# A change to a kernel

A Trainium2 kernel in raw Bass. Each change is traced through the code before it is run; then its result is given, and at the end why.

## The reference

~~~python
import numpy as np
import jax
import jax.numpy as jnp
def _softmax(x, axis=-1):
    return jax.nn.softmax(x, axis=axis)
def _gelu(x):
    return jax.nn.gelu(x, approximate=True)
def _silu(x):
    return jax.nn.silu(x)
def _sigmoid(x):
    return jax.nn.sigmoid(x)
def _layernorm(x, axis=-1, eps=1e-05):
    m = jnp.mean(x, axis=axis, keepdims=True)
    v = jnp.var(x, axis=axis, keepdims=True)
    return (x - m) / jnp.sqrt(v + eps)
def _scatter_add(tgt, idx, src, axis=0):
    return tgt.at[idx].add(src)
def _segment_sum(src, seg, n):
    return jax.ops.segment_sum(src, seg, n)
kernel_name = 'mk_rec_standalone_d1_rec_r8_596371'
def setup_inputs(seed: int=0):
    np.random.seed(seed)
    _w = jnp.asarray
    def _rec_inputs():
        import jax
        import jax.numpy as jnp
        _rk = jax.random.key(seed)
        r_state = -0.000928989 + 1.00043 * jax.random.normal(jax.random.fold_in(_rk, 1), (2048, 256), jnp.float32)
        r_token = jax.random.randint(jax.random.fold_in(_rk, 2), (2048,), 49, 31986, jnp.int32)
        return (r_state, r_token)
    r_state, r_token = _rec_inputs()
    def _L0_rec_setup():
        import jax, jax.numpy as jnp
        import numpy as np
        VOCAB = 4000
        HIDDEN = 256
        NLAYERS = 6
        BATCH = 512
        key = jax.random.key(seed)
        k1, k2, k3, k4 = jax.random.split(key, 4)
        state = jax.random.normal(k1, (BATCH, HIDDEN), dtype=jnp.float32)
        token = jax.random.randint(k2, (BATCH,), 0, VOCAB, dtype=jnp.int32)
        ih = jax.random.normal(k3, (NLAYERS, VOCAB, HIDDEN), dtype=jnp.float32) * 0.02
        hh = jax.random.normal(k4, (NLAYERS, HIDDEN, HIDDEN), dtype=jnp.float32) * 0.02
        return {'state': state, 'token': token, 'ih': ih, 'hh': hh}
    _L0_rec_all = _L0_rec_setup()
    _L0_rec_in = {k: v for k, v in _L0_rec_all.items() if k in ('ih', 'hh')}
    del _L0_rec_all
    return {'r_state': r_state, 'r_token': r_token, 'L0_rec_ih': _L0_rec_in['ih'], 'L0_rec_hh': _L0_rec_in['hh']}
def reference(r_state, r_token, L0_rec_ih, L0_rec_hh):
    import jax
    import jax.numpy as jnp
    def _L0_rec_ref(state, token, ih, hh):
        import jax, jax.numpy as jnp
        import numpy as np
        VOCAB = 4000
        HIDDEN = 256
        NLAYERS = 6
        BATCH = 512
        n_layers = ih.shape[0]
        for i in range(n_layers):
            gate = ih[i][token]
            state = jnp.tanh(state + jnp.matmul(state, hh[i]) * gate)
        return state
    y = _L0_rec_ref(r_state, r_token, L0_rec_ih, L0_rec_hh)
    return y
_drawn_inputs = setup_inputs
def setup_inputs(seed=0):
    import zlib
    import numpy as np
    out = dict(_drawn_inputs(seed))
    spreads = {}
    factors = {'L0_rec_ih': 3.854, 'L0_rec_hh': 3.835}
    for name, (base, spread) in spreads.items():
        noise = np.random.default_rng([zlib.crc32(name.encode()), seed]).standard_normal(out[name].shape)
        drawn = base * np.exp(spread * noise) if base else spread * noise
        out[name] = jnp.asarray(drawn.astype(out[name].dtype))
    for name, factor in factors.items():
        out[name] = (out[name] * factor).astype(out[name].dtype)
    return out
~~~

## The kernel

This version passes the check below.

~~~python
import concourse.bass as bass
from concourse import mybir
from contextlib import ExitStack
def gated_recurrence(nc, token, state_cols, state_rows, weights, gate_rows, out):
    fp32, fp16 = mybir.dt.float32, mybir.dt.float16
    i32, u32 = mybir.dt.int32, mybir.dt.uint32
    ALU = mybir.AluOpType
    ACT = mybir.ActivationFunctionType
    P = 128
    ROWS = token.shape[0]
    LAYERS, _, KC, HID = weights.shape
    VOCAB = gate_rows.shape[0] - (P - 1)
    TILES = ROWS // P
    PAIR = 2
    PAIRS = TILES // PAIR
    LAST = LAYERS - 1
    SPLIT = LAYERS - 1
    order = [(l, q) for l in range(LAYERS) for q in range(PAIRS)]
    at = {lq: i for i, lq in enumerate(order)}
    STEPS = len(order)
    END = STEPS - 1
    DMA_PAIRS = (1, 3, 5, 7)
    LAST_TURN = (LAST - 1, PAIRS - 1)
    TURN_LAG = 3
    HEAD_LAG, HEAD_ROWS_LAG = 3, 1
    REST_LAG, REST_ROWS_LAG = 4, 2
    LAST_ON_DVE = (3, 5, 7)
    WHOLE = 3
    ACT_FILLS = {-1: (4, 7, 10), 1: (12,), 3: (14,)}
    DVE_FILLS = {-1: (3, 5, 6, 8, 9), 0: (11,), 2: (13,), 3: (15,)}
    GROUPS = ((0, 1), (1, SPLIT))
    SUMS_AT = {0: 0, 2: 1, 3: 2, 4: 3, 5: 4}
    TOTALS_AT = {3: 0, 9: 1}
    HEADS_AT = {3: 0, 12: 1, 20: 2, 28: 3, 36: 4}
    RESTS_AT = {4: 0, 13: 1, 21: 2, 29: 3, 37: 4}
    WARM = 9
    TOP = 14
    STATE_SCALE = float(2 ** 15)
    MANTISSA, BIAS = 23, 127
    INDEX_STEPS, SCALE_STEPS = 3, 4
    LOAD_LAG = 3
    PRODUCTS, TURNED, COPIES = 3, 2, 2
    def by_dma(i):
        return order[i][0] < LAST and order[i][1] in DMA_PAIRS and order[i] != LAST_TURN
    def by_pe(i):
        return order[i][0] < LAST and not by_dma(i)
    def on_pool(i):
        layer, q = order[i]
        return layer > 0 and not (layer == LAST and q in LAST_ON_DVE)
    def pe_turns(i):
        return sum(by_pe(n) for n in range(i + 1))
    def dma_turns(i):
        return sum(by_dma(n) for n in range(i + 1))
    def pool_adds(i):
        return sum(on_pool(n) for n in range(i + 1))
    def vector_adds(i):
        return i + 1 - pool_adds(i)
    def landed(l, q):
        return 16 * (l + 1)
    def cuts(i):
        return [slice(j, j + 1) for j in range(PAIR)] if i == END else [slice(0, PAIR)]
    with ExitStack() as ctx:
        def sb(name, shape, dt):
            return ctx.enter_context(nc.sbuf_tensor(name, shape, dt))
        def ps(name, shape, dt):
            return ctx.enter_context(nc.psum_tensor(name, shape, dt))
        def sem(name):
            return ctx.enter_context(nc.semaphore(name))
        state = sb("state", [P, TILES, HID], fp32)
        first_cols = sb("first_cols", [P, PAIRS, KC, PAIR * P], fp32)
        split_cols = sb("split_cols", [P, PAIRS, 2, PAIR, KC, P], fp16)
        split_rows = sb("split_rows", [P, PAIRS, 2, PAIR, HID], fp16)
        gates = sb("gates", [P, TILES, LAYERS, HID], fp32)
        last_row = sb("last_row", [P, LAYERS * HID], fp32)
        sums = sb("sums", [P, PAIRS, PAIR, HID], fp32)
        w_full = sb("w_full", [P, LAYERS, KC * HID], fp32)
        w_head = sb("w_head", [P, SPLIT, KC * HID], fp16)
        w_rest = sb("w_rest", [P, SPLIT, KC * HID], fp16)
        w_abs = sb("w_abs", [P, KC * HID], fp32)
        w_sum = sb("w_sum", [P, SPLIT], fp32)
        w_total = sb("w_total", [P, SPLIT], fp32)
        w_expo = sb("w_expo", [P, SPLIT], i32)
        w_up = sb("w_up", [P, SPLIT], i32)
        w_down = sb("w_down", [P, SPLIT], i32)
        ones = sb("ones", [P, P], fp32)
        ident = sb("ident", [P, P], fp32)
        tok = sb("tok", [P, TILES], i32)
        wrap = sb("wrap", [P, TILES], fp32)
        tok_wrapped = sb("tok_wrapped", [P, TILES], fp32)
        index = sb("index", [P, TILES], u32)
        limit = sb("limit", [P, 1], i32)
        limit_f = sb("limit_f", [P, 1], fp32)
        products = [ps(f"products{n}", [P, PAIR, HID], fp32) for n in range(PRODUCTS)]
        turned = [ps(f"turned{n}", [P, PAIR, KC, P], fp32) for n in range(TURNED)]
        copies = [ps(f"copies{n}", [P, PAIR, HID], fp32) for n in range(COPIES)]
        spare = ps("spare", [P, PAIR, HID], fp32)
        tok_in = sem("tok_in")
        last_in = sem("last_in")
        w_in = [sem(f"w_in{l}") for l in range(LAYERS)]
        cols_in = [sem(f"cols_in{q}") for q in range(PAIRS)]
        rows_in = [sem(f"rows_in{q}") for q in range(PAIRS)]
        gates_in = [sem(f"gates_in{q}") for q in range(PAIRS)]
        act_filled = sem("act_filled")
        vector_filled = sem("vector_filled")
        ident_zero = sem("ident_zero")
        ident_ready = sem("ident_ready")
        limit_ready = sem("limit_ready")
        ones_ready = sem("ones_ready")
        index_steps = sem("index_steps")
        scale_steps = sem("scale_steps")
        w_sum_ready = sem("w_sum_ready")
        total_ready = sem("total_ready")
        w_head_ready = sem("w_head_ready")
        w_rest_ready = sem("w_rest_ready")
        product_ready = sem("product_ready")
        gated_ready = sem("gated_ready")
        vector_added = sem("vector_added")
        pool_added = sem("pool_added")
        state_ready = sem("state_ready")
        turned_ready = sem("turned_ready")
        turned_in = [sem(f"turned_in{q}") for q in range(PAIRS)]
        copy_ready = sem("copy_ready")
        head_ready = sem("head_ready")
        rest_ready = sem("rest_ready")
        head_rows_ready = sem("head_rows_ready")
        rest_rows_ready = sem("rest_rows_ready")
        stored = sem("stored")
        def pair_rows(t, q):
            return t[:, PAIR * q:PAIR * (q + 1), :]
        def product_bank(i, cut):
            return spare if cut.stop - cut.start < PAIR and cut.start > 0 else products[i % PRODUCTS]
        def turned_bank(i):
            return turned[(pe_turns(i) - 1) % TURNED]
        def copy_bank(i):
            return copies[(dma_turns(i) - 1) % COPIES]
        block = ctx.enter_context(nc.Block())
        @block.sync
        def _(sp):
            def load_cols(q):
                sp.dma_start(first_cols[:, q].rearrange("p c r -> p (c r)"),
                             state_cols[q].rearrange("k c r -> k (c r)")).then_inc(cols_in[q], 16)
            def load_rows(q):
                sp.dma_start(pair_rows(state, q), pair_rows(state_rows, q)).then_inc(rows_in[q], 16)
            def load_weights(l):
                sp.dma_start(w_full[:, l], weights[l].rearrange("p c n -> p (c n)")).then_inc(w_in[l], 16)
            sp.dma_start(tok[:, :], token.rearrange("(p t) -> p t", t=TILES)).then_inc(tok_in, 16)
            sp.dma_start(last_row[:, :], gate_rows[VOCAB - 1:]).then_inc(last_in, 16)
            load_cols(0)
            load_weights(0)
            load_cols(1)
            load_rows(0)
            for i in range(STEPS):
                if i + 2 < PAIRS:
                    sp.wait_ge(product_ready, i + 1)
                    load_cols(i + 2)
                    load_rows(i + 1)
                    if i == 0:
                        load_weights(1)
                    elif i <= 2:
                        load_weights(2 * i)
                        load_weights(2 * i + 1)
                elif i + 2 == PAIRS:
                    load_rows(i + 1)
                if i >= LOAD_LAG and by_dma(i - LOAD_LAG):
                    q = order[i - LOAD_LAG][1]
                    sp.wait_ge(rest_rows_ready, dma_turns(i - LOAD_LAG))
                    sp.dma_start_transpose(split_cols[:, q].rearrange("p s j k r -> p (s j k) r"),
                                           split_rows[:, q].rearrange("p s j n -> p (s j n)")).then_inc(turned_in[q], 16)
            out_v = out.rearrange("(p t) h -> p t h", t=TILES)
            stores = 0
            for i in range(STEPS):
                layer, q = order[i]
                if layer == LAST:
                    for n, cut in enumerate(cuts(i)):
                        stores += 1
                        sp.wait_ge(state_ready, i + 1 + n)
                        sp.dma_start(pair_rows(out_v, q)[:, cut], pair_rows(state, q)[:, cut]).then_inc(stored, 16)
            sp.wait_ge(stored, 16 * stores)
        @block.gpsimd
        def _(pool):
            nc.gpsimd.iota(limit[:, :], pattern=[[0, 1]], base=VOCAB - 1, channel_multiplier=1).then_inc(limit_ready, 1)
            nc.gpsimd.memset(ident[:, :], 0.0).then_inc(ident_zero, 1)
            pool.wait_ge(ident_zero, 1)
            nc.gpsimd.affine_select(out=ident[:, :], in_=ident[:, :], compare_op=ALU.not_equal, fill=1.0,
                                    base=0, pattern=[[-1, P]], channel_multiplier=1).then_inc(ident_ready, 1)
            pool.wait_ge(index_steps, INDEX_STEPS)
            by_act = [t for tiles in ACT_FILLS.values() for t in tiles]
            by_vector = [t for tiles in DVE_FILLS.values() for t in tiles]
            for t in range(TILES):
                offset = bass.IndirectOffsetOnAxis(ap=index[:, t:t + 1], axis=0)
                row = gates[:, t].rearrange("p l h -> p (l h)")
                if t < WHOLE:
                    pool.indirect_dma_start(row, None, gate_rows, offset).then_inc(gates_in[t // PAIR], 16)
                    continue
                if t in by_act:
                    pool.wait_ge(act_filled, by_act.index(t) + 1)
                else:
                    pool.wait_ge(vector_filled, by_vector.index(t) + 1)
                pool.indirect_dma_start(row, None, gate_rows, offset, bounds_check=VOCAB - 1,
                                        oob_is_err=False).then_inc(gates_in[t // PAIR], 16)
            for i in range(STEPS):
                if on_pool(i):
                    q = order[i][1]
                    pool.wait_ge(gated_ready, i + 1)
                    nc.gpsimd.tensor_tensor(sums[:, q], sums[:, q], pair_rows(state, q),
                                            ALU.add).then_inc(pool_added, 1)
        @block.tensor
        def _(pe):
            def first_product(q, j, bank):
                for k in range(KC):
                    last = nc.tensor.matmul(bank[:, j, :], first_cols[:, q, k, j * P:(j + 1) * P],
                                            w_full[:, 0, k * HID:(k + 1) * HID],
                                            start=(k == 0), stop=(k == KC - 1))
                return last
            def split_product(l, q, j, bank):
                terms = [(s, w, k) for k in range(KC) for s, w in ((0, w_head), (0, w_rest), (1, w_head))]
                for n, (s, w, k) in enumerate(terms):
                    last = nc.tensor.matmul(bank[:, j, :], split_cols[:, q, s, j, k, :],
                                            w[:, l - 1, k * HID:(k + 1) * HID],
                                            start=(n == 0), stop=(n == len(terms) - 1))
                return last
            def product(i):
                layer, q = order[i]
                if layer == 0:
                    pe.wait_ge(cols_in[q], 16)
                    if i == 0:
                        pe.wait_ge(w_in[0], 16)
                elif by_dma(at[layer - 1, q]):
                    pe.wait_ge(turned_in[q], landed(layer - 1, q))
                else:
                    pe.wait_ge(rest_ready, pe_turns(at[layer - 1, q]))
                if layer > 0 and q == 0:
                    pe.wait_ge(w_rest_ready, layer)
                if i >= PRODUCTS:
                    pe.wait_ge(gated_ready, i + 1 - PRODUCTS)
                for cut in cuts(i):
                    bank = product_bank(i, cut)
                    for j in range(cut.start, cut.stop):
                        last = first_product(q, j, bank) if layer == 0 else split_product(layer, q, j, bank)
                    last.then_inc(product_ready, 1)
            def turn(i):
                q = order[i][1]
                pe.wait_ge(state_ready, i + 1)
                if pe_turns(i) > TURNED:
                    pe.wait_ge(rest_ready, pe_turns(i) - TURNED)
                for j in range(PAIR):
                    for k in range(KC):
                        last = nc.tensor.transpose(turned_bank(i)[:, j, k, :],
                                                   state[:, PAIR * q + j, k * P:(k + 1) * P], ident[:, :])
                last.then_inc(turned_ready, 1)
            def totals(group):
                lo, hi = GROUPS[group]
                pe.wait_ge(w_sum_ready, hi)
                nc.tensor.matmul(spare[:, 0, lo:hi], ones[:, :], w_sum[:, lo:hi],
                                 start=True, stop=True).then_inc(total_ready, 1)
            pe.wait_ge(ones_ready, 1)
            for _ in range(WARM):
                nc.tensor.matmul(spare[:, 0, 0:P], ones[:, :], ones[:, :], start=True, stop=True)
            pe.wait_ge(ident_ready, 1)
            for i in range(STEPS):
                product(i)
                if i in TOTALS_AT:
                    totals(TOTALS_AT[i])
                if i >= TURN_LAG and by_pe(i - TURN_LAG):
                    turn(i - TURN_LAG)
        @block.scalar
        def _(act):
            def fill(t):
                act.wait_ge(last_in, 16)
                nc.scalar.activation(gates[:, t].rearrange("p l h -> p (l h)"), last_row[:, :],
                                     ACT.Copy).then_inc(act_filled, 1)
            def w_sums(l):
                act.wait_ge(w_in[1 + l], 16)
                if l >= 1:
                    act.wait_ge(w_sum_ready, l)
                nc.scalar.activation(w_abs[:, :], w_full[:, 1 + l, :], ACT.Abs,
                                     accum_out=w_sum[:, l:l + 1]).then_inc(w_sum_ready, 1)
            def w_make_head(l):
                act.wait_ge(scale_steps, (1 if l == 0 else 2) * SCALE_STEPS)
                nc.scalar.activation(w_head[:, l, :], w_full[:, 1 + l, :], ACT.Copy,
                                     scale=w_up[:, :].bitcast(fp32)[:, l:l + 1]).then_inc(w_head_ready, 1)
            def make_head(i):
                q = order[i][1]
                act.wait_ge(turned_ready, pe_turns(i))
                nc.scalar.activation(split_cols[:, q, 0], turned_bank(i)[:, :, :, :], ACT.Copy,
                                     scale=STATE_SCALE).then_inc(head_ready, 1)
            def make_head_rows(i):
                q = order[i][1]
                act.wait_ge(copy_ready, dma_turns(i))
                nc.scalar.activation(split_rows[:, q, 0], copy_bank(i)[:, :, :], ACT.Copy,
                                     scale=STATE_SCALE).then_inc(head_rows_ready, 1)
            def new_state(i):
                q = order[i][1]
                if on_pool(i):
                    act.wait_ge(pool_added, pool_adds(i))
                else:
                    act.wait_ge(vector_added, vector_adds(i))
                for n, cut in enumerate(cuts(i)):
                    if n >= 1:
                        act.wait_ge(vector_added, vector_adds(i) + n)
                    nc.scalar.activation(pair_rows(state, q)[:, cut], sums[:, q, cut], ACT.Tanh).then_inc(state_ready, 1)
                if by_dma(i):
                    if dma_turns(i) > COPIES:
                        act.wait_ge(rest_rows_ready, dma_turns(i) - COPIES)
                    nc.scalar.activation(copy_bank(i)[:, :, :], sums[:, q], ACT.Tanh).then_inc(copy_ready, 1)
            for t in ACT_FILLS[-1]:
                fill(t)
            for i in range(STEPS):
                if i >= HEAD_LAG and by_pe(i - HEAD_LAG):
                    make_head(i - HEAD_LAG)
                if i >= HEAD_ROWS_LAG and by_dma(i - HEAD_ROWS_LAG):
                    make_head_rows(i - HEAD_ROWS_LAG)
                new_state(i)
                for t in ACT_FILLS.get(i, ()):
                    fill(t)
                if i in SUMS_AT:
                    w_sums(SUMS_AT[i])
                if i in HEADS_AT:
                    w_make_head(HEADS_AT[i])
        @block.vector
        def _(dve):
            def fill(t):
                dve.wait_ge(last_in, 16)
                nc.vector.tensor_copy(gates[:, t].rearrange("p l h -> p (l h)"),
                                      last_row[:, :]).then_inc(vector_filled, 1)
            def scales(group):
                lo, hi = GROUPS[group]
                done = group * SCALE_STEPS
                dve.wait_ge(total_ready, group + 1)
                nc.vector.tensor_scalar(w_total[:, lo:hi], spare[:, 0, lo:hi], 2.0 ** -90, None,
                                        ALU.max).then_inc(scale_steps, 1)
                dve.wait_ge(scale_steps, done + 1)
                nc.vector.tensor_scalar(w_expo[:, lo:hi], w_total[:, lo:hi].bitcast(i32), 0x7F800000, None,
                                        ALU.bitwise_and).then_inc(scale_steps, 1)
                dve.wait_ge(scale_steps, done + 2)
                nc.vector.tensor_scalar(w_up[:, lo:hi], w_expo[:, lo:hi], -1.0,
                                        float((2 * BIAS + TOP) << MANTISSA),
                                        ALU.mult, ALU.add).then_inc(scale_steps, 1)
                nc.vector.tensor_scalar(w_down[:, lo:hi], w_expo[:, lo:hi], -float((TOP + 15) << MANTISSA), None,
                                        ALU.add).then_inc(scale_steps, 1)
            def w_make_rest(l):
                dve.wait_ge(w_head_ready, l + 1)
                nc.vector.scalar_tensor_tensor(out=w_rest[:, l, :], in0=w_full[:, 1 + l, :],
                                               scalar=w_up[:, :].bitcast(fp32)[:, l:l + 1], in1=w_head[:, l, :],
                                               op0=ALU.mult, op1=ALU.subtract).then_inc(w_rest_ready, 1)
            def gated(i, n, cut):
                layer, q = order[i]
                dve.wait_ge(product_ready, i + 1 + n)
                if layer == 0:
                    dve.wait_ge(gates_in[q], 16 * PAIR)
                product = product_bank(i, cut)[:, cut]
                g = pair_rows(gates, q)[:, cut, layer, :]
                if layer == 0:
                    nc.vector.tensor_tensor(sums[:, q, cut], product, g, ALU.mult).then_inc(gated_ready, 1)
                else:
                    down = w_down[:, :].bitcast(fp32)[:, layer - 1:layer]
                    nc.vector.scalar_tensor_tensor(out=sums[:, q, cut], in0=product, scalar=down, in1=g,
                                                   op0=ALU.mult, op1=ALU.mult).then_inc(gated_ready, 1)
            def add_state(i, n, cut):
                layer, q = order[i]
                dve.wait_ge(gated_ready, i + 1 + n)
                if layer == 0:
                    dve.wait_ge(rows_in[q], 16)
                nc.vector.tensor_tensor(sums[:, q, cut], sums[:, q, cut], pair_rows(state, q)[:, cut],
                                        ALU.add).then_inc(vector_added, 1)
            def make_rest(i):
                q = order[i][1]
                dve.wait_ge(head_ready, pe_turns(i))
                nc.vector.scalar_tensor_tensor(out=split_cols[:, q, 1], in0=turned_bank(i)[:, :, :, :],
                                               scalar=STATE_SCALE, in1=split_cols[:, q, 0], op0=ALU.mult,
                                               op1=ALU.subtract).then_inc(rest_ready, 1)
            def make_rest_rows(i):
                q = order[i][1]
                dve.wait_ge(head_rows_ready, dma_turns(i))
                nc.vector.scalar_tensor_tensor(out=split_rows[:, q, 1], in0=copy_bank(i)[:, :, :], scalar=STATE_SCALE,
                                               in1=split_rows[:, q, 0], op0=ALU.mult,
                                               op1=ALU.subtract).then_inc(rest_rows_ready, 1)
            nc.vector.memset(ones[:, :], 1.0).then_inc(ones_ready, 1)
            dve.wait_ge(limit_ready, 1)
            nc.vector.tensor_copy(limit_f[:, :], limit[:, :]).then_inc(limit_ready, 1)
            dve.wait_ge(tok_in, 16)
            nc.vector.tensor_scalar(wrap[:, :], tok[:, :], 0.0, float(VOCAB), ALU.is_lt,
                                    ALU.mult).then_inc(index_steps, 1)
            dve.wait_ge(index_steps, 1)
            nc.vector.tensor_tensor(tok_wrapped[:, :], tok[:, :], wrap[:, :], ALU.add).then_inc(index_steps, 1)
            dve.wait_ge(index_steps, 2)
            dve.wait_ge(limit_ready, 2)
            nc.vector.tensor_scalar(index[:, :], tok_wrapped[:, :], 0.0, limit_f[:, 0:1], ALU.max,
                                    ALU.min).then_inc(index_steps, 1)
            for t in DVE_FILLS[-1]:
                fill(t)
            for i in range(STEPS):
                for n, cut in enumerate(cuts(i)):
                    gated(i, n, cut)
                    if n == 0 and i >= REST_LAG and by_pe(i - REST_LAG):
                        make_rest(i - REST_LAG)
                    if n == 0 and i >= REST_ROWS_LAG and by_dma(i - REST_ROWS_LAG):
                        make_rest_rows(i - REST_ROWS_LAG)
                    if not on_pool(i):
                        add_state(i, n, cut)
                for t in DVE_FILLS.get(i, ()):
                    fill(t)
                if i in TOTALS_AT:
                    scales(TOTALS_AT[i])
                if i in RESTS_AT:
                    w_make_rest(RESTS_AT[i])
def kernel(**inputs):
    import numpy as _np
    import concourse.bacc as _bacc
    from concourse import mybir as _mybir
    from concourse.bass_utils import run_bass_kernel_spmd as _run
    state = _np.asarray(inputs["r_state"])
    token = _np.asarray(inputs["r_token"])
    ih = _np.asarray(inputs["L0_rec_ih"])
    hh = _np.asarray(inputs["L0_rec_hh"])
    rows, hid = state.shape
    layers, vocab, _ = ih.shape
    tiles, chunks = rows // 128, hid // 128
    gate_rows = ih.transpose(1, 0, 2).reshape(vocab, layers * hid)
    gate_rows = _np.concatenate([gate_rows, _np.repeat(gate_rows[-1:], 127, axis=0)])
    host = {
        "token": token,
        "state_cols": state.reshape(128, tiles // 2, 2, chunks, 128).transpose(1, 4, 3, 2, 0).reshape(
            tiles // 2, 128, chunks, 256),
        "state_rows": state.reshape(128, tiles, hid),
        "weights": hh.reshape(layers, chunks, 128, hid).transpose(0, 2, 1, 3),
        "gate_rows": gate_rows,
    }
    nc = _bacc.Bacc("TRN2", target_bir_lowering=False, num_devices=1)
    arrays, args = {}, []
    for name, a in host.items():
        a = _np.ascontiguousarray(a)
        arrays[f"in_{name}"] = a
        args.append(nc.dram_tensor(f"in_{name}", a.shape, _mybir.dt.from_np(a.dtype), kind="ExternalInput").ap())
    args.append(nc.dram_tensor("out_0", (rows, hid), _mybir.dt.float32, kind="ExternalOutput").ap())
    gated_recurrence(nc, *args)
    r = _run(nc, [arrays], core_ids=[0])
    return r.results[0]["out_0"]
~~~

## The check

Each version is built for the chip and then run in the instruction-level simulator with its race detector on. The run must end, and the outputs must be finite and agree with the reference within bounds. A version can fail by a data race, a semaphore race, a deadlock, NaN or inf, wrong values, a read of memory that it has not written, or a refusal by the build. The simulator fills memory that was never written with NaN and refuses most reads of bytes that still belong to an earlier tile. The race detector takes semaphore waits and drains, with what follows from them, as order. Queue order serves between TensorE's matmuls and transposes, except in the row-tile case below; on another engine it does not order a compute instruction's write after an earlier compute instruction's read, whatever the distance. It also counts as data races, when nothing orders them, two engines on one PSUM bank and 32-partition quadrant, reads included; two matmuls from different row tiles of one tiling mode into one bank and quadrant; and two Pool instructions in which different Q7 cores both read or both write the same 16 partitions, the cores being counted from each operand's start partition. A wait on an engine's compute instruction covers its earlier compute instructions. Most reads of SBUF or PSUM bytes last written under another tensor's name are refused, padding included.

## Change 1, to the kernel above

~~~diff
--- before.py
+++ after.py
@@ -1,7 +1,7 @@
 import concourse.bass as bass
 from concourse import mybir
 from contextlib import ExitStack
-def gated_recurrence(nc, token, state_cols, state_rows, weights, gate_rows, out):
+def gated_recurrence(nc, token, state_cols, weights, gate_rows, out):
     fp32, fp16 = mybir.dt.float32, mybir.dt.float16
     i32, u32 = mybir.dt.int32, mybir.dt.uint32
     ALU = mybir.AluOpType
@@ -22,22 +22,24 @@
     DMA_PAIRS = (1, 3, 5, 7)
     LAST_TURN = (LAST - 1, PAIRS - 1)
     TURN_LAG = 3
+    ROWS_LAG = 2
     HEAD_LAG, HEAD_ROWS_LAG = 3, 1
     REST_LAG, REST_ROWS_LAG = 4, 2
-    LAST_ON_DVE = (3, 5, 7)
+    LAST_ON_DVE = (3, 5, 6, 7)
     WHOLE = 3
-    ACT_FILLS = {-1: (4, 7, 10), 1: (12,), 3: (14,)}
-    DVE_FILLS = {-1: (3, 5, 6, 8, 9), 0: (11,), 2: (13,), 3: (15,)}
+    ACT_FILLS = {-1: (4, 6, 9, 11, 13), 0: (14,), 1: (15,)}
+    DVE_FILLS = {-1: (3, 5, 7, 8, 10, 12)}
     GROUPS = ((0, 1), (1, SPLIT))
-    SUMS_AT = {0: 0, 2: 1, 3: 2, 4: 3, 5: 4}
-    TOTALS_AT = {3: 0, 9: 1}
-    HEADS_AT = {3: 0, 12: 1, 20: 2, 28: 3, 36: 4}
-    RESTS_AT = {4: 0, 13: 1, 21: 2, 29: 3, 37: 4}
+    SUMS_AT = {1: 0, 3: 1, 4: 2, 5: 3, 6: 4}
+    TOTALS_AT = {4: 0, 10: 1}
+    HEADS_AT = {5: 0, 13: 1, 21: 2, 29: 3, 37: 4}
+    RESTS_AT = {6: 0, 14: 1, 22: 2, 30: 3, 38: 4}
     WARM = 9
     TOP = 14
     STATE_SCALE = float(2 ** 15)
     MANTISSA, BIAS = 23, 127
     INDEX_STEPS, SCALE_STEPS = 3, 4
+    AHEAD = 3
     LOAD_LAG = 3
     PRODUCTS, TURNED, COPIES = 3, 2, 2
     def by_dma(i):
@@ -98,7 +100,7 @@
         last_in = sem("last_in")
         w_in = [sem(f"w_in{l}") for l in range(LAYERS)]
         cols_in = [sem(f"cols_in{q}") for q in range(PAIRS)]
-        rows_in = [sem(f"rows_in{q}") for q in range(PAIRS)]
+        rows_ready = sem("rows_ready")
         gates_in = [sem(f"gates_in{q}") for q in range(PAIRS)]
         act_filled = sem("act_filled")
         vector_filled = sem("vector_filled")
@@ -131,6 +133,8 @@
             return spare if cut.stop - cut.start < PAIR and cut.start > 0 else products[i % PRODUCTS]
         def turned_bank(i):
             return turned[(pe_turns(i) - 1) % TURNED]
+        def totals_bank(group):
+            return spare[:, 0, :] if group > 0 else turned[TURNED - 1][:, 0, 0, :]
         def copy_bank(i):
             return copies[(dma_turns(i) - 1) % COPIES]
         block = ctx.enter_context(nc.Block())
@@ -139,28 +143,19 @@
             def load_cols(q):
                 sp.dma_start(first_cols[:, q].rearrange("p c r -> p (c r)"),
                              state_cols[q].rearrange("k c r -> k (c r)")).then_inc(cols_in[q], 16)
-            def load_rows(q):
-                sp.dma_start(pair_rows(state, q), pair_rows(state_rows, q)).then_inc(rows_in[q], 16)
             def load_weights(l):
                 sp.dma_start(w_full[:, l], weights[l].rearrange("p c n -> p (c n)")).then_inc(w_in[l], 16)
             sp.dma_start(tok[:, :], token.rearrange("(p t) -> p t", t=TILES)).then_inc(tok_in, 16)
             sp.dma_start(last_row[:, :], gate_rows[VOCAB - 1:]).then_inc(last_in, 16)
             load_cols(0)
             load_weights(0)
-            load_cols(1)
-            load_rows(0)
-            for i in range(STEPS):
-                if i + 2 < PAIRS:
+            for q in range(1, AHEAD):
+                load_cols(q)
+            for i in range(STEPS):
+                if i + AHEAD < PAIRS:
                     sp.wait_ge(product_ready, i + 1)
-                    load_cols(i + 2)
-                    load_rows(i + 1)
-                    if i == 0:
-                        load_weights(1)
-                    elif i <= 2:
-                        load_weights(2 * i)
-                        load_weights(2 * i + 1)
-                elif i + 2 == PAIRS:
-                    load_rows(i + 1)
+                    load_cols(i + AHEAD)
+                    load_weights(i + 1)
                 if i >= LOAD_LAG and by_dma(i - LOAD_LAG):
                     q = order[i - LOAD_LAG][1]
                     sp.wait_ge(rest_rows_ready, dma_turns(i - LOAD_LAG))
@@ -243,15 +238,27 @@
                 pe.wait_ge(state_ready, i + 1)
                 if pe_turns(i) > TURNED:
                     pe.wait_ge(rest_ready, pe_turns(i) - TURNED)
+                elif pe_turns(i) == TURNED:
+                    pe.wait_ge(scale_steps, 1)
                 for j in range(PAIR):
                     for k in range(KC):
                         last = nc.tensor.transpose(turned_bank(i)[:, j, k, :],
                                                    state[:, PAIR * q + j, k * P:(k + 1) * P], ident[:, :])
                 last.then_inc(turned_ready, 1)
+            def turn_first(q):
+                if q >= 1:
+                    pe.wait_ge(vector_added, q)
+                for j in range(PAIR):
+                    for k in range(KC):
+                        last = nc.tensor.transpose(spare[:, j, k * P:(k + 1) * P],
+                                                   first_cols[:, q, k, j * P:(j + 1) * P], ident[:, :])
+                last.then_inc(rows_ready, 1)
             def totals(group):
                 lo, hi = GROUPS[group]
                 pe.wait_ge(w_sum_ready, hi)
-                nc.tensor.matmul(spare[:, 0, lo:hi], ones[:, :], w_sum[:, lo:hi],
+                if group > 0:
+                    pe.wait_ge(vector_added, PAIRS)
+                nc.tensor.matmul(totals_bank(group)[:, lo:hi], ones[:, :], w_sum[:, lo:hi],
                                  start=True, stop=True).then_inc(total_ready, 1)
             pe.wait_ge(ones_ready, 1)
             for _ in range(WARM):
@@ -259,6 +266,8 @@
             pe.wait_ge(ident_ready, 1)
             for i in range(STEPS):
                 product(i)
+                if 0 <= i - ROWS_LAG < PAIRS:
+                    turn_first(i - ROWS_LAG)
                 if i in TOTALS_AT:
                     totals(TOTALS_AT[i])
                 if i >= TURN_LAG and by_pe(i - TURN_LAG):
@@ -327,7 +336,7 @@
                 lo, hi = GROUPS[group]
                 done = group * SCALE_STEPS
                 dve.wait_ge(total_ready, group + 1)
-                nc.vector.tensor_scalar(w_total[:, lo:hi], spare[:, 0, lo:hi], 2.0 ** -90, None,
+                nc.vector.tensor_scalar(w_total[:, lo:hi], totals_bank(group)[:, lo:hi], 2.0 ** -90, None,
                                         ALU.max).then_inc(scale_steps, 1)
                 dve.wait_ge(scale_steps, done + 1)
                 nc.vector.tensor_scalar(w_expo[:, lo:hi], w_total[:, lo:hi].bitcast(i32), 0x7F800000, None,
@@ -360,8 +369,9 @@
                 layer, q = order[i]
                 dve.wait_ge(gated_ready, i + 1 + n)
                 if layer == 0:
-                    dve.wait_ge(rows_in[q], 16)
-                nc.vector.tensor_tensor(sums[:, q, cut], sums[:, q, cut], pair_rows(state, q)[:, cut],
+                    dve.wait_ge(rows_ready, q + 1)
+                old = spare if layer == 0 else pair_rows(state, q)
+                nc.vector.tensor_tensor(sums[:, q, cut], sums[:, q, cut], old[:, cut],
                                         ALU.add).then_inc(vector_added, 1)
             def make_rest(i):
                 q = order[i][1]
@@ -422,7 +432,6 @@
         "token": token,
         "state_cols": state.reshape(128, tiles // 2, 2, chunks, 128).transpose(1, 4, 3, 2, 0).reshape(
             tiles // 2, 128, chunks, 256),
-        "state_rows": state.reshape(128, tiles, hid),
         "weights": hh.reshape(layers, chunks, 128, hid).transpose(0, 2, 1, 3),
         "gate_rows": gate_rows,
     }
~~~

### Trace

1. Hunks in the diff's order.
 - Signature and host dict: `state_rows` goes.
 - Constants: `ROWS_LAG = 2` and `AHEAD = 3` are new; `LAST_ON_DVE` gains 6; the fill lists and `SUMS_AT`, `TOTALS_AT`, `HEADS_AT`, `RESTS_AT` move.
 - Semaphores: the list `rows_in` becomes one `rows_ready`.
 - `totals_bank(group)`: group 0 uses `turned[1][:, 0, 0, :]`, group 1 uses `spare`.
 - sync: the row loads go; columns and weights get a new order.
 - tensor: `turn` gains a wait on `scale_steps`; `turn_first` is new and writes `spare`; `totals` gains a wait on `vector_added`.
 - vector: `scales` reads `totals_bank`; `add_state` reads `spare` in layer 0.

2. Sizes. ROWS is 2048, so TILES = 16, PAIRS = 8, LAYERS = 6, STEPS = 48, END = 47. Layer 0 is steps 0 to 7. `by_pe` holds there for q = 0, 2, 4, 6, with `pe_turns` 1, 2, 3, 4; `on_pool` is false there, so all eight layer-0 adds run on the Vector engine.

3. Host and signature. The args are token, state_cols, weights, gate_rows, out, in the order of the dict, matching the new signature. `state` has no load now. Is it read before it is written? Layer 0's `add_state` takes `old = spare`; the first write is Tanh in `new_state`, and `turn` waits `state_ready, i + 1` before reading. Closed by that wait.

4. Fills. ACT order is 4, 6, 9, 11, 13, 14, 15; Vector order is 3, 5, 7, 8, 10, 12. With `WHOLE = 3` they cover 3 to 15 once each. The gather for tile 14 waits `act_filled` 6, filled after ACT's step 0, which needs only `gates_in[0]`, from tiles 0 and 1. The gather of tile 15 waits count 7, after ACT's step 1, needing tiles 2 and 3; tile 3 is Vector's first fill, before its loop. No cycle.

5. Sync. Columns 0, 1, 2 load first. Trips i = 0 to 4 load columns 3 to 7 and weights 1 to 5; trip 5 has 5 + 3 = 8 and stops. Everything is loaded. Trip i waits `product_ready, i + 1`, and `product(i)` needs columns i, already queued by then.

6. Data of `turn_first`. `state_cols[q]` holds [k, c, j*128 + p], so transposing `first_cols[:, q, k, j*P:(j+1)*P]` gives [p, k] of tile 2q + j, chunk k, into `spare[:, j, k*P:(k+1)*P]`. Values match the old rows. It runs two steps after `product(q)`, which waited `cols_in[q]`. The output is fp32 in PSUM, legal for TensorE. `add_state` has one SBUF and one PSUM tensor input; the Trainium skill's PSUM page allows at most one tensor input from PSUM, so it is legal.

7. Reuse of `spare`. Writers: the warm matmuls, `turn_first`, `totals(1)`, and END's second cut. `turn_first(q)` waits `vector_added, q`, so the add of step q - 1 has read the bank. `totals(1)`, at PE step 10, waits `vector_added, PAIRS`, which is the read of step 7. The reader of rows waits `rows_ready, q + 1`. No bank conflict with the Vector engine is found. END's second cut follows `gated_ready, 45`, long after `scales(1)`.

8. Reuse of `turned[1]`. `turned_bank(2)` is `turned[(2 - 1) % 2]`, the same bank as group 0's total. `totals(0)` runs at PE step 4. `turn(2)` at PE step 5 has `pe_turns(2) == 2`, so it takes `elif pe_turns(i) == TURNED: pe.wait_ge(scale_steps, 1)`. The first increment is the Vector `tensor_scalar` that reads the total. This orders the overwrite after the read. The question is what must run before that increment.

9. Trace of both queues, early trips. PE's body is `product(i)`, `turn_first(i - 2)`, `totals`, `turn(i - 3)`.
 - PE 0 and 1: products 0 and 1.
 - PE 2: product 2, `turn_first(0)`; `rows_ready` = 1.
 - PE 3: product 3 waits `gated_ready` 1; `turn_first(1)` waits `vector_added` 1, then `rows_ready` = 2; `turn(0)` waits `state_ready` 1, available from the first add.
 - PE 4: product 4 (`gated_ready` 2), `turn_first(2)` with `vector_added` 2, `rows_ready` = 3; `totals(0)` waits `w_sum_ready` 1, which ACT makes after its step 1.
 - PE 5: product 5 (`gated_ready` 3), `turn_first(3)` after `vector_added` 3, `rows_ready` = 4; then `turn(2)`, since q = 2 is by PE, waits `state_ready` 3 and `scale_steps` 1.
 
 Vector's body is `gated(i)`, a rest if due, `add_state(i)`, then fills, then `scales` if i is in `TOTALS_AT`, then `w_make_rest` if i is in `RESTS_AT`. Steps 0 to 3 take `rows_ready` 1 to 4 and pass. Step 4: `gated(4)` needs `product_ready` 5, present; `make_rest(0)` needs `head_ready` 1, made by ACT at its step 3 from `turn(0)`; then `add_state(4)` runs `dve.wait_ge(rows_ready, q + 1)` with q = 4, so it needs 5.

10. Who raises `rows_ready` to 5? Only `last.then_inc(rows_ready, 1)` in `turn_first(4)`, called when i - 2 = 4, thus at PE step 6. PE step 6 is behind `turn(2)` in the same queue. `turn(2)` needs `scale_steps` 1, raised only in `scales(0)`, which `TOTALS_AT = {4: 0, 10: 1}` puts after the step-4 loop over cuts, hence after `add_state(4)`. The chain closes: `turn(2)` on PE waits for `scales(0)`, that waits behind `add_state(4)` in Vector's queue, that waits for `turn_first(4)`, that sits behind `turn(2)`.

11. Can anything break the cycle? `cuts(4)` is one whole cut and `on_pool(4)` is false, so `add_state(4)` is not skipped. No other instruction increments `scale_steps` or `rows_ready`. The Trainium skill describes a strict FIFO for VectorE; TensorE's queue only pulls LDWEIGHTS forward, while the transposes that raise `rows_ready` are matmuls in program order. The cycle does not depend on timing.

12. Remaining places. Had execution gone on, group 1 needs `rows_ready` 8 from PE step 9, one step before `totals(1)` at PE 10, so there is no cycle there. Heads at ACT step 5 wait `scale_steps` 4, blocked here only by the same cycle. `LAST_ON_DVE` with 6 changes counts through `on_pool` consistently in `pool_adds` and `vector_adds`. The new operands raise no build objection.

13. Forecast. The `spare` and `turned[1]` hand-offs are ordered, so no data race is expected ahead of the stop. One fault is certain on every schedule: PE step 5 and Vector step 4 wait on each other, with `rows_ready` at 4 and `scale_steps` at 0. The run should stop as a deadlock in layer 0.

Verdict before the run: it deadlocks (chance of passing: 2 in 100).

### Result

The version deadlocked.

~~~text
DeadlockException: Deadlock detected!
simulate(): machine quiescent with 31 timeline(s) still parked — deadlock:
  core 0 I-1103: parked on SemWait { wait: SyncWait { sync_type: semaphore, id: 139, ant_name: Some("vector_added"), wait_mode: sem_ge_imm, wait_value: Some(5), wait_reg: None }, receive_overhead_ns: 8 }
  core 0 I-1376: parked on SemWait { wait: SyncWait { sync_type: semaphore, id: 116, ant_name: Some("rows_ready"), wait_mode: sem_ge_imm, wait_value: Some(5), wait_reg: None }, receive_overhead_ns: 7 }
  core 0 I-201: parked on SemWait { wait: SyncWait { sync_type: semaphore, id: 138, ant_name: Some("gated_ready"), wait_mode: sem_ge_imm, wait_value: Some(9), wait_reg: None }, receive_overhead_ns: 35 }
[cut]
~~~

## Trying a fix

Step 10 found it. The wait `rows_ready` 5 is its `add_state(4)`; `vector_added` 5 and `gated_ready` 9 are downstream; the rest is cut. `product(8)`, needing `w_rest_ready` 1, also blocks `turn_first(6)`, hence `add_state(6)`, before `w_make_rest(0)`. Only the earlier `ROWS_LAG` cures both.

~~~diff
--- before.py
+++ after.py
@@ -23,5 +23,5 @@
     LAST_TURN = (LAST - 1, PAIRS - 1)
     TURN_LAG = 3
-    ROWS_LAG = 2
+    ROWS_LAG = 1
     HEAD_LAG, HEAD_ROWS_LAG = 3, 1
     REST_LAG, REST_ROWS_LAG = 4, 2
~~~

`turn_first(4)` now precedes `turn(2)` at PE step 5, and `turn_first(6)` precedes `product(8)`, so `scales(0)` and `w_make_rest(0)` become reachable. Each `turn_first(q)` still waits for `vector_added` q, whose add needs only earlier PE steps. The columns were waited for by `product(q)`, and the hand-offs of `spare` stay ordered. The risk is a fault beyond layer 0 that the stop hid; none shows in the counts. Chance of passing: 92 in 100.

The patched version passed the check.

The pass confirms that moving `turn_first` one step forward clears the stop. It was not run on a chip. It cures the fault and keeps the change, but gives up slack: `product(q + 2)` now stands behind `turn_first(q)`. "Only the earlier `ROWS_LAG` cures both" is false: by the code, `TOTALS_AT` with `3: 0` plus `RESTS_AT` with `5: 0` would too. No run isolated the second cycle.

## Why change 1 failed

An in-order queue must not wait for work that needs something issued behind the wait. The change set this off with rows made by `turn_first` and a new `scale_steps` wait in `turn`. Before it, the old rows came by DMA under `rows_in`, so no layer-0 add needed PE beyond its own product.

The same rule closes a second cycle, by the code. `RESTS_AT = {6: 0, ...}` puts `w_make_rest(0)` after `add_state(6)`, whose rows came from `turn_first(6)` at PE step 8, behind `product(8)` and its wait for that rest. The passing kernel made it at step 4.

A chip would hang too: the hang page of the Trainium skill names unsatisfiable semaphore waits as a cause. Not run there.

The trace in hindsight. The forecast of a deadlock was right, for the right cause; steps 9 and 10 decided it.

Step 13's "One fault" counts too few. Step 12 follows the heads and group 1 but not `w_make_rest(0)`, on which `product(8)` waits, so the second cycle went unseen.

Step 4 is false in "which needs only `gates_in[0]`": ACT step 0 waits `vector_added` 1, and that add also needs `product_ready` 1 and `rows_ready` 1, raised by `turn_first(0)`. Neither needs the gather of tile 14, so its conclusion of no cycle stands.

Step 3's "Closed by that wait" covers only the pairs that PE turns: in layer 0, pairs 1, 3, 5 and 7 have no `turn`. Their first read of `state` is the layer-1 add, which `copy_ready`, the transposing DMA under `turned_in`, and `gated_ready` put after the Tanh, so no early read arises there either.

The patched version keeps the fills and the waits on the `spare` and `turned[1]` hand-offs, and it passes, which settles those doubts for the simulator. PE's wait on `scale_steps` rests on the code, as the message is cut.

To carry over. When a change adds a wait to an in-order queue, list what the awaited instruction needs and what stands ahead of it in its own queue, and follow the waits among these through the other queues. Check that none of it needs an instruction issued behind the new wait. Then do the same for the waits that were there before, since a new dependency, or work moved later in any of the queues, can close a cycle through them too.
